# A change to a kernel

A Trainium2 kernel in Tile for eight cores. Each change is traced through the code before it is run; then its result is given, and at the end why.

## The inputs

From the reference program:

~~~python
kernel_name = 'mk_recurrent_d1_jaxref_r8_1aa4d4'
_drawn_inputs = setup_float32
def setup_float32(seed: int=0):
    np.random.seed(seed)
    _w = jnp.asarray
    def _L0_attn_setup():
        import jax, jax.numpy as jnp
        import numpy as np
        DIM = 128
        DIM_HEADS = 128
        HEADS = 8
        DHEAD = DIM_HEADS // HEADS
        EPS = 1e-06
        def _l2norm(t, axis=-1):
            n = jnp.sqrt(jnp.sum(t * t, axis=axis, keepdims=True))
            return t / jnp.maximum(n, 1e-12)
        key = jax.random.key(0)
        k1, k2, k3 = jax.random.split(key, 3)
        x = jax.random.normal(k1, (8, 512, DIM), dtype=jnp.float32)
        norm_weight = jnp.ones((DIM,), dtype=jnp.float32)
        w_qkv = jax.random.normal(k2, (3 * DIM_HEADS, DIM), dtype=jnp.float32) * (1.0 / np.sqrt(DIM))
        temperature = jnp.zeros((HEADS, 1, 1), dtype=jnp.float32)
        w_out = jax.random.normal(k3, (DIM, DIM_HEADS), dtype=jnp.float32) * (1.0 / np.sqrt(DIM_HEADS))
        return {'x': x, 'norm_weight': norm_weight, 'w_qkv': w_qkv, 'temperature': temperature, 'w_out': w_out}
    _L0_attn_in = _L0_attn_setup()
    def _L0_ffn_setup():
        import jax, jax.numpy as jnp
        import numpy as np
        B, S, D, E, F = (2, 256, 128, 8, 512)
        key = jax.random.key(0)
        ks = jax.random.split(key, 4)
        return {'hidden_states': jax.random.normal(ks[0], (B, S, D), dtype=jnp.float32), 'Wr': jax.random.normal(ks[1], (D, E), dtype=jnp.float32) * (1.0 / np.sqrt(D)), 'W1': jax.random.normal(ks[2], (E, D, F), dtype=jnp.float32) * (1.0 / np.sqrt(D)), 'b1': jnp.zeros((E, F), dtype=jnp.float32), 'W2': jax.random.normal(ks[3], (E, F, D), dtype=jnp.float32) * (1.0 / np.sqrt(F)), 'b2': jnp.zeros((E, D), dtype=jnp.float32)}
    _L0_ffn_in = _L0_ffn_setup()
    _d = {'L0_attn_x': _L0_attn_in['x'], 'L0_attn_norm_weight': _L0_attn_in['norm_weight'], 'L0_attn_w_qkv': _L0_attn_in['w_qkv'], 'L0_attn_temperature': _L0_attn_in['temperature'], 'L0_attn_w_out': _L0_attn_in['w_out'], 'L0_ffn_Wr': _L0_ffn_in['Wr'], 'L0_ffn_W1': _L0_ffn_in['W1'], 'L0_ffn_b1': _L0_ffn_in['b1'], 'L0_ffn_W2': _L0_ffn_in['W2'], 'L0_ffn_b2': _L0_ffn_in['b2']}
    _x0 = _d['L0_attn_x']
    _d['L0_attn_x'] = jax.random.normal(jax.random.fold_in(jax.random.key(0), 1), (2, 1024, 128), dtype=_x0.dtype)
    del _x0
    return _d
def setup_float32(seed=0):
    import zlib
    import numpy as np
    out = dict(_drawn_inputs(seed))
    spreads = {'L0_attn_norm_weight': (1.0, 0.6),
     'L0_attn_temperature': (0.0, 2.0),
     'L0_ffn_b1': (0.0, 0.8),
     'L0_ffn_b2': (0.0, 0.8)}
    factors = {}
    for name, (base, spread) in spreads.items():
        noise = np.random.default_rng([zlib.crc32(name.encode()), seed]).standard_normal(out[name].shape)
        drawn = base * np.exp(spread * noise) if base else spread * noise
        out[name] = jnp.asarray(drawn.astype(out[name].dtype))
    for name, factor in factors.items():
        out[name] = (out[name] * factor).astype(out[name].dtype)
    return out
def setup_inputs():
    return {k: jnp.asarray(v).astype(jnp.bfloat16) for k, v in setup_float32(0).items()}
~~~

## The kernel

This version passes the check below.

~~~python
from contextlib import ExitStack
import numpy as np
from concourse import bass, mybir
from concourse.libnrt import get_dma_mask_from_physical, logical_to_physical_core_id, PhysicalAddress
F32 = mybir.dt.float32
F16 = mybir.dt.float16
BF = mybir.dt.bfloat16
I32 = mybir.dt.int32
ACT = mybir.ActivationFunctionType
ALU = mybir.AluOpType
AX = mybir.AxisListType
ENG = mybir.EngineType
NE, FF, D, C = 8, 512, 128, 64
NS = NE * C
ROUNDS = 256 // C
FULL = int(np.float32(C).view(np.int32))
def input_shard_spec():
    return {"L0_attn_x": ("core_a", ("core_b", "hbm"), None)}
def kernel(tc, ins, outs):
    nc = tc.nc
    x, out = ins["L0_attn_x"], outs[0]
    wr, w1, w2 = ins["L0_ffn_Wr"], ins["L0_ffn_W1"], ins["L0_ffn_W2"]
    b1, b2 = ins["L0_ffn_b1"], ins["L0_ffn_b2"]
    wqkv, wout = ins["L0_attn_w_qkv"], ins["L0_attn_w_out"]
    nw, temp = ins["L0_attn_norm_weight"], ins["L0_attn_temperature"]
    V, S, G, T = nc.vector, nc.scalar, nc.gpsimd, nc.tensor
    with (
        tc.sbuf_pool(name="wk", bufs=1) as wk,
        tc.psum_pool(name="ps", bufs=8) as psp,
        tc.manual_schedule(engines={ENG.PE, ENG.Activation, ENG.DVE, ENG.Pool, ENG.SP}),
    ):
        def mm(o, l, r, **k):
            k.setdefault("start", True)
            k.setdefault("stop", True)
            T.matmul(o, lhsT=l, rhs=r, **k)
        def core(arm):
            first = arm.logical - arm.logical % 8
            return arm.logical % 8, lambda q: logical_to_physical_core_id(first + q, arm.node_id_4, trn_type="TRN2")
        def psum(shape, dt, name):
            return psp.tile(shape, dt, name=name, tag="ps")
        def sb(shape, dt, name):
            return wk.tile(shape, dt, name=name)
        x_sb = sb([128, 2, D], BF, "x_sb")
        wr_sb = sb([128, NE], BF, "wr_sb")
        wq_sb = sb([128, 3, D], BF, "wq_sb")
        wo_sb = sb([128, D], BF, "wo_sb")
        b1w = sb([128, FF], BF, "b1w")
        b2r = sb([128, D], BF, "b2r")
        nw_sb = sb([128, 1], BF, "nw_sb")
        tp_sb = sb([128, 1], BF, "tp_sb")
        w1_sb = [sb([128, 2, FF], BF, f"w1_{k}") for k in range(4)]
        w2_sb = [sb([128, 2, 4, D], BF, f"w2_{k}") for k in range(4)]
        def w1_load(k):
            nc.sync.dma_start(out=w1_sb[k][:], in_=w1[2 * k:2 * k + 2].rearrange("e d f -> d e f"))
        def w2_load(k, h=None):
            if h is None:
                nc.sync.dma_start(out=w2_sb[k][:], in_=w2[2 * k:2 * k + 2].rearrange("e (p c) d -> p e c d", c=4))
            else:
                nc.sync.dma_start(out=w2_sb[k][:, h], in_=w2[2 * k + h].rearrange("(p c) d -> p c d", c=4))
        nc.sync.dma_start(out=x_sb[:], in_=x.rearrange("o (p j) d -> p (o j) d", j=2))
        nc.sync.dma_start(out=wr_sb[:], in_=wr[:, :])
        nc.sync.dma_start(out=wq_sb[:], in_=wqkv.rearrange("(p t) c -> p t c", t=3))
        w1_load(0)
        w1_load(1)
        nc.sync.dma_start(out=b1w[64:72, :], in_=b1[:, :])
        nc.sync.dma_start(out=b1w[96:104, :], in_=b1[:, :])
        w1_load(2)
        w1_load(3)
        w2_load(0)
        nc.sync.dma_start(out=wo_sb[:], in_=wout[:, :])
        NP = 34
        gall = sb([128, 4, NP], F32, "gall")
        every = sb([128, 8, 2 * D], BF, "every")
        ident = sb([128, 128], BF, "ident")
        ones = sb([128, 128], BF, "ones")
        nones = sb([128, 128], BF, "nones")
        cm = sb([128, 128], BF, "cm")
        tri = sb([128, 128], BF, "tri")
        one = sb([1, 1], F32, "one")
        ee = sb([128, 1], F32, "ee")
        ev = sb([128, 2, 2], F32, "ev")
        base = sb([1, 2, NE], BF, "base")
        G.iota(base[:], pattern=[[0, 2], [-256, NE]], base=2048, channel_multiplier=0, allow_small_or_imprecise_dtypes=True)
        V.memset(one[:], 1.0)
        V.memset(ident[:], 1.0)
        G.affine_select(out=ident[:], in_=ident[:], compare_op=ALU.is_equal, fill=0.0, base=0,
                        pattern=[[-1, 128]], channel_multiplier=1)
        G.dma_start(out=nw_sb[:], in_=nw.rearrange("(p o) -> p o", o=1))
        for g in range(2):
            G.dma_start(out=b1w[32 * g:32 * g + 8, :], in_=b1[:, :])
        V.memset(tri[:], -1.0)
        V.memset(cm[:], 1.0 / 128.0)
        V.memset(ones[:], 1.0)
        V.memset(nones[:], -1.0)
        V.memset(ee[:], 2.718281828459045)
        V.memset(ev[:], -0.5)
        V.memset(every[:, 1:6, :], 0.0)
        far = sb([128, NP], F32, "far")
        V.memset(far[:], 0.0)
        warm = sb([1, 1], F32, "warm")
        S.activation(warm[:], one[:], ACT.Gelu)
        S.mul(b2r[:], ones[:], 0.0)
        S.mul(every[:, 6:8, :], ones[:, 0:1].broadcast_to([128, 512]).rearrange("p (r f) -> p r f", r=2), 0.0)
        G.affine_select(out=tri[:], in_=tri[:], compare_op=ALU.is_ge, fill=0.0, base=-1,
                        pattern=[[1, 128]], channel_multiplier=-1)
        tv = temp[:, :, 0]
        G.dma_start(out=tp_sb[:], in_=bass.AP(tensor=tv.tensor, offset=tv.offset, ap=[[1, 8], [0, 16], [1, 1]]))
        eb8 = sb([128, 8, 1], F32, "eb8")
        eb = sb([128, 8, C], BF, "eb")
        V.reduce_sum(eb8[:, :, 0], ident[:].rearrange("p (g r) -> p r g", g=4)[:, 0:8, :], axis=AX.X)
        own = sb([128, 2, 1], F32, "own")
        V.reduce_sum(own[:, :, 0], ident[:].rearrange("p (a b j) -> p b a j", b=2, j=16), axis=AX.XY)
        V.tensor_scalar(far[:, 0:32].rearrange("p (b j) -> p b j", b=2), own[:].broadcast_to([128, 2, 16]), 1e14, -1e14,
                        ALU.mult, ALU.add)
        st = sb([128, 2, 6], F32, "st")
        mv = sb([128, 2, 2], F32, "mv")
        var = mv[:, :, 1]
        pp = psum([128, 2, NE], F32, "p_p")
        pxT = psum([128, 256], F32, "p_xT")
        pw = psum([128, NE], F32, "p_w")
        mm(pp[:], ones[0:1, :], base[:], stop=False)
        pk = psum([128, 512], F32, "p_keep")
        def keep(n):
            mm(pk[:, 0:n], ones[:], ones[:, 0:1].broadcast_to([128, n]))
        for n in (512, 512, 256, 128):
            keep(n)
        for j in range(2):
            mm(pxT[:, j * 128:(j + 1) * 128], x_sb[:, j, :], ident[:])
            V.bn_stats(st[:, j, :], x_sb[:, j, :])
        keep(256)
        mm(pw[:], cm[:], wr_sb[:])
        keep(256)
        keep(256)
        xT = sb([128, 256], BF, "xT")
        S.copy(xT[:], pxT[:])
        S.copy(eb[:], eb8[:].broadcast_to([128, 8, C]))
        nwf = sb([128, 1], F32, "nwf")
        S.copy(nwf[:], nw_sb[:])
        for j in range(2):
            V.bn_aggr(mv[:, j, :], st[:, j, :])
        vv = sb([128, 2, 2], F32, "vv")
        V.tensor_scalar(vv[:, 1, :], var, 1.0 + 1e-6, 1e-11, ALU.mult, ALU.add)
        wrc = sb([128, 2, NE], BF, "wrc")
        wrf = sb([128, NE], F32, "wrf")
        V.tensor_tensor(wrc[:, 0, :], wr_sb[:], pw[:], ALU.subtract)
        V.tensor_tensor(wrf[:], wr_sb[:], pw[:], ALU.subtract)
        r2 = sb([128, 2], F32, "r2")
        V.reciprocal(r2[:], vv[:, 1, :])
        V.tensor_tensor(wrc[:, 1, :], wrf[:], wrc[:, 0, :], ALU.subtract)
        rs = sb([128, 2, 2], F32, "rs")
        G.tensor_scalar(vv[:, 0, :], var, 1e-5, None, ALU.add)
        G.tensor_tensor(rs[:], vv[:], ev[:], ALU.pow)
        ion = sb([128, NE, C], F16, "ion")
        G.iota(ion[:], pattern=[[-256, NE], [-1, C]], base=2048, channel_multiplier=0, allow_small_or_imprecise_dtypes=True)
        exchanges = ExitStack()
        cc = exchanges.enter_context(tc.collective(replica_groups=[list(range(8))], shared_outs=[gall[:, 0:3, :], every[:]], sems=3))
        tpf = sb([128, 1], F32, "tpf")
        G.tensor_copy(tpf[:], tp_sb[:])
        et = sb([128, 1], F32, "et")
        G.tensor_tensor(et[:], ee[:], tpf[:], ALU.pow)
        xc = sb([128, 2, D], BF, "xc")
        xr = sb([128, 2, D], BF, "xr")
        for j in range(2):
            V.tensor_scalar(xc[:, j, :], x_sb[:, j, :], mv[:, j, 0:1], None, ALU.subtract)
        pwT = psum([128, 3, D], F32, "p_wT")
        for t in range(3):
            mm(pwT[:, t, :], wq_sb[:, t, :], ident[:])
        pl = psum([128, 2, NE], F32, "p_l")
        for j in range(2):
            for i in range(2):
                mm(pl[:, j, :], xT[:, j * 128:(j + 1) * 128], wrc[:, i, :], start=i == 0, stop=i == 1)
        keep(512)
        keep(128)
        mx = sb([128, 2, 1], F32, "mx")
        V.tensor_scalar(xr[:, 0, :], xc[:, 0, :], r2[:, 0:1], None, ALU.mult)
        V.reduce_max(mx[:, :, 0], pl[:], axis=AX.X)
        V.tensor_scalar(xr[:, 1, :], xc[:, 1, :], r2[:, 1:2], None, ALU.mult)
        pg = psum([128, 128], F32, "p_gram")
        for j in range(2):
            mm(pg[:], xc[:, j, :], xr[:, j, :], start=j == 0, stop=j == 1)
        wT = sb([128, 3 * D], BF, "wT")
        wTv = wT[:].rearrange("c (p t) -> c t p", t=3)
        S.mul(wTv[:, :, 0:86], pwT[:, :, 0:86], nwf[:])
        gram = sb([128, 128], BF, "gram")
        S.copy(gram[:], pg[:])
        mask = sb([128, 2, NE], BF, "mask")
        V.tensor_tensor(mask[:], pl[:], mx[:].broadcast_to([128, 2, NE]), ALU.is_equal)
        lc = sb([128, 2, NE], F32, "lc")
        S.copy(lc[:], pl[:])
        keep(96)
        mm(pp[:], tri[:], mask[:], start=False, stop=False)
        mm(pp[:, 1, :], nones[:], mask[:, 0, :], start=False)
        pct = psum([128, NE], F32, "p_ct")
        for j in range(2):
            mm(pct[:], ones[:], mask[:, j, :], start=j == 0, stop=j == 1)
        pxc = psum([128, 256], BF, "p_xcT")
        for j in range(2):
            T.transpose(pxc[:, j * 128:(j + 1) * 128], xc[:, j, :], ident[:])
        pt1 = [psum([128, 128], F32, f"p_t1{t}") for t in range(2)]
        for t in (1, 0):
            mm(pt1[t][:], gram[:], wT[:, t * D:(t + 1) * D])
        xcT = sb([128, 256], BF, "xcT")
        S.copy(xcT[:], pxc[:])
        xn = sb([128, 2, D], BF, "xn")
        for j in range(2):
            V.tensor_scalar(xn[:, j, :], xc[:, j, :], rs[:, 0, j:j + 1], None, ALU.mult)
        cd = sb([128, 2, NE], F32, "cd")
        code = sb([128, 2], F32, "code")
        for j in range(2):
            V.tensor_tensor_reduce(out=cd[:, j, :], in0=pp[:, j, :], in1=mask[:, j, :], scale=1.0, scalar=0.0,
                                   op0=ALU.mult, op1=ALU.max, accum_out=code[:, j:j + 1])
        flag = sb([1, 1], F32, "flag")
        V.reduce_max(flag[:], pct[0:1, :], axis=AX.X)
        phs = {}
        def banks(phs):
            for q in range(2):
                for g in range(4):
                    h, cp = g // 2, g % 2
                    r = slice(32 * g, 32 * g + 8)
                    mm(phs[h, cp][:, q, :], b1w[r, 2 * cp + q::4], eb[r, 4 * h:4 * h + 4, :], start=q == 0, stop=False)
        for h in range(2):
            for cp in range(2):
                phs[h, cp] = psum([128, 2, 256], F32, f"ph{h}{cp}")
        banks(phs)
        oh = sb([128, 2, NS], BF, "oh")
        ionf = ion[:].rearrange("p e c -> p (e c)")
        def one_hot(h, j):
            s = slice(h * 256, h * 256 + 256)
            V.tensor_scalar(oh[:, j, s], ionf[:, s], code[:, j:j + 1], None, ALU.is_equal)
        t1k = sb([128, 128], BF, "t1k")
        S.copy(t1k[:], pt1[1][:])
        S.mul(wTv[:, :, 86:128], pwT[:, :, 86:128], nwf[:])
        sq = sb([128, 2, D], BF, "sq")
        one_hot(0, 0)
        for t in range(2):
            V.tensor_tensor(sq[:, t, :], wT[:, t * D:(t + 1) * D], pt1[t][:], ALU.mult)
        S.copy(b2r[0:1, 0:1], sq[0:1, 0, 0:1])
        nc.sync.dma_start(out=b2r[0:NE, :], in_=b2[:, :])
        w2_load(1)
        w2_load(2)
        for h in range(2):
            w2_load(3, h)
        one_hot(0, 1)
        one_hot(1, 0)
        def gather(ps, o_, h, js=range(2)):
            for j in js:
                mm(ps[:], xn[:, j, :], o_[:, j, h * 256:(h + 1) * 256], start=j == 0, stop=j == 1)
        pS = psum([128, NP], F32, "p_s")
        for g in range(4):
            r = slice(32 * g, 32 * g + 32)
            mm(pS[r, 0:32], wT[:, r], t1k[:, r])
        psel = [psum([128, 256], F32, f"p_sel{h}") for h in range(2)]
        gather(psel[0], oh, 0, [0])
        for t in range(2):
            mm(pS[:, 32 + t:33 + t], sq[:, t, :], ones[:, 0:1])
        gather(psel[0], oh, 0, [1])
        pay = gall[:, 3, :]
        V.tensor_tensor(pay, pS[:], far[:], ALU.add)
        one_hot(1, 1)
        xs = sb([128, NS], BF, "xs")
        S.copy(xs[:, 0:256], psel[0][:])
        ly = sb([128, 2, NE], F32, "ly")
        for j in range(2):
            V.tensor_scalar(ly[:, j, :], lc[:, j, :], mx[:, j, :], rs[:, 0, j:j + 1], ALU.subtract, ALU.mult)
        th = sb([128, 2, NE], F32, "th")
        ht = sb([128, 2, 4, 256], BF, "ht")
        def up(ph, ht_, xs_, h, cp):
            for q in range(2):
                c = 2 * cp + q
                for e in range(4 * h, 4 * h + 4):
                    s = slice((e - 4 * h) * C, (e - 4 * h) * C + C)
                    mm(ph[:, q, s], w1_sb[e // 2][:, e % 2, c::4], xs_[:, e * C:e * C + C], start=False,
                       stop=q == 1 and e % 4 == 3)
            S.activation(ht_[:, h, 2 * cp:2 * cp + 2, :], ph[:], ACT.Gelu)
        gather(psel[1], oh, 1)
        S.copy(xs[:, 256:512], psel[1][:])
        pv = psum([128, 256], F32, "p_v")
        mm(pv[:], wT[:, 2 * D:3 * D], xcT[:])
        vT = sb([128, 256], BF, "vT")
        S.activation(th[:], ly[:], ACT.Tanh, scale=0.5)
        V.tensor_copy(vT[:], pv[:])
        dn = sb([128, 2, NE], F32, "dn")
        V.tensor_scalar(dn[:], th[:], -1.0, 1.0, ALU.mult, ALU.add)
        V.reciprocal(dn[:], dn[:])
        up(phs[0, 0], ht, xs, 0, 0)
        up(phs[0, 1], ht, xs, 0, 1)
        for arm in tc.SwitchCoreId([ENG.Pool], n=128):
            r, phys = core(arm)
            def near(d):
                return phys(r // 4 * 4 + (r + d) % 4)
            for d in range(1, 4):
                pa = PhysicalAddress.from_phys(near(d), node_id=arm.node_id_4)
                cc.remote_dma(gall[:, d - 1, :], pay, remote_sem=cc.sems[0], pid=pa.pnc, routing_id=pa.rid,
                              dma_engine_mask=get_dma_mask_from_physical(near(0), near(d)))
            n = sum(bin(get_dma_mask_from_physical(near(-d), near(0))).count("1") for d in range(1, 4))
            cc.wait_inc(cc.sems[0], n, acquire=[gall[:, 0:3, :]])
        accd = sb([128, 2, D], BF, "accd")
        G.memset(accd[:], 0.0)
        def transposed(po_, o_, q):
            for k in range(2):
                for j in range(2):
                    T.transpose(po_[:, k, j, :], o_[:, j, (2 * q + k) * 128:(2 * q + k + 1) * 128], ident[:])
        oht = sb([128, 4, 2, 128], BF, "oht")
        woT = sb([128, D], BF, "woT")
        poh = psum([128, 4, 2, 128], BF, "p_oh")
        for q in range(2):
            transposed(poh[:, 2 * q:2 * q + 2], oh, q)
        for cp in range(2):
            up(phs[1, cp], ht, xs, 1, cp)
        pwo = psum([128, D], BF, "p_wo")
        T.transpose(pwo[:], wo_sb[:], ident[:])
        val = nc.values_load(flag[0:1, 0:1].bitcast(I32), min_val=0,
                             max_val=2**31 - 1, skip_runtime_bounds_check_because="only compared with zero")
        ex = sb([128, 2, NE], F32, "ex")
        pm = sb([128, 2], F32, "pm")
        cf = sb([128, 2], F32, "cf")
        gs = sb([128, NP], F32, "gs")
        n2 = sb([128, 2], F32, "n2")
        rn = sb([128, 2], F32, "rn")
        V.reduce_sum(gs[:, 32:34], gall[:, :, 32:34].rearrange("p r f -> p f r"), axis=AX.X)
        V.tensor_scalar(n2[:], gs[:, 32:34], 1e-24, None, ALU.max)
        G.tensor_tensor(rn[:], n2[:], ev[:, 0, :], ALU.pow)
        V.reduce_sum(gs[:, 0:32], gall[:, :, 0:32].rearrange("p r f -> p f r"), axis=AX.X)
        V.tensor_scalar(gs[:, 0:32], gs[:, 0:32], et[:], 0.5, ALU.mult, ALU.mult)
        V.tensor_copy(oht[:, 0:2], poh[:, 0:2])
        rk = sb([128, 32], F32, "rk")
        V.transpose(rk[:], rn[:, 1:2].broadcast_to([128, 32]))
        V.scalar_tensor_tensor(ex[:], th[:], 1.0, dn[:], ALU.add, ALU.mult)
        sim = sb([128, 32], F32, "sim")
        smx = sb([128, 1], F32, "smx")
        V.tensor_tensor_reduce(out=sim[:], in0=gs[:, 0:32], in1=rk[:], scale=rn[:, 0:1], scalar=-3e38, op0=ALU.mult,
                               op1=ALU.max, accum_out=smx[:])
        S.copy(woT[:], pwo[:])
        tt = sb([128, 32], F32, "tt")
        S.activation(tt[:], sim[:], ACT.Tanh, bias=smx[:], scale=-1.0)
        V.tensor_copy(oht[:, 2:4], poh[:, 2:4])
        dd = sb([128, 32], F32, "dd")
        V.tensor_scalar(dd[:], tt[:], 1.0, None, ALU.add)
        V.reduce_sum(pm[:], ex[:], axis=AX.X)
        V.reciprocal(dd[:], dd[:])
        V.reciprocal(pm[:], pm[:])
        hp = sb([128, 2], F32, "hp")
        ex2 = sb([128, 32], F32, "ex2")
        sm = sb([128, 1], F32, "sm")
        V.scalar_tensor_tensor(ex2[:], tt[:], -1.0, dd[:], ALU.add, ALU.mult, accum_out=sm[:])
        V.tensor_scalar(hp[:], pm[:], 0.5, None, ALU.mult)
        V.reciprocal(sm[:], sm[:])
        V.tensor_tensor(cf[:], hp[:], rs[:, 1, :], ALU.mult)
        at = sb([128, 32], BF, "at")
        V.tensor_scalar(at[:], ex2[:], sm[:], None, ALU.mult)
        y = sb([128, 4, D], BF, "y")
        def down(po, ht_, k):
            for c in range(-1, 4):
                for h in range(2):
                    s = (2 * k + h) % 4 * C
                    if c < 0:
                        mm(po[h * 64:h * 64 + 64, :], eb[:, 2 * k + h, :], b2r[:], stop=False)
                    else:
                        mm(po[h * 64:h * 64 + 64, :], ht_[:, k // 2, c, s:s + C], w2_sb[k][:, h, c, :], start=False, stop=c == 3)
        po = []
        acc = []
        for k in range(4):
            po.append(psum([128, D], F32, f"po{k}"))
            down(po[k], ht, k)
            S.copy(y[:, k, :], po[k][:])
        acc = [psum([128, D], F32, f"acc{j}") for j in range(2)]
        for k in range(3):
            for j in range(2):
                mm(acc[j][:], oht[:, k, j, :], y[:, k, :], start=k == 0, stop=False)
        for j in range(2):
            mm(acc[j][:], oht[:, 3, j, :], y[:, 3, :], start=False)
        p1 = psum([128, 128], F32, "p_t1")
        for g in range(4):
            s = slice(32 * g, 32 * g + 32)
            mm(p1[s, :], at[s, :], woT[s, :])
        t1 = sb([128, 128], BF, "t1")
        V.tensor_copy(t1[:], p1[:])
        p3 = [psum([128, D], F32, f"p_so{j}") for j in range(2)]
        for j in range(2):
            mm(p3[j][:], vT[:, j * 128:(j + 1) * 128], t1[:])
        def finish(acc, p3, tz, az, g, o):
            for j in range(2):
                S.activation(tz[:, j, :], acc[j][:], ACT.Tanh, scale=hp[:, j:j + 1])
            S.mul(az[:], acc[1][:], cf[:, 1:2])
            V.scalar_tensor_tensor(tz[:, 0, :], tz[:, 0, :], 1.0, acc[0][:], ALU.add, ALU.mult)
            V.scalar_tensor_tensor(tz[:, 1, :], tz[:, 1, :], 1.0, az[:], ALU.add, ALU.mult)
            V.scalar_tensor_tensor(g[:, 0, :], p3[0][:], cf[:, 0:1], tz[:, 0, :], ALU.mult, ALU.mult)
            V.tensor_tensor(g[:, 1, :], p3[1][:], tz[:, 1, :], ALU.mult)
            for j in range(2):
                V.tensor_add(o[:, j, :], g[:, j, :], x_sb[:, j, :])
        def results(n):
            return (sb([128, 2, D], F32, f"tz{n}"), sb([128, D], F32, f"az{n}"), sb([128, 2, D], BF, f"g{n}"),
                    sb([128, 2, D], BF, f"o{n}"))
        res = results("")
        finish(acc, p3, *res)
        code_r = sb([128, 2], F32, "code_r")
        oh_r = sb([128, 2, NS], BF, "oh_r")
        xs_r = sb([128, NS], BF, "xs_r")
        ht_r = sb([128, 2, 4, 256], BF, "ht_r")
        oht_r = sb([128, 4, 2, 128], BF, "oht_r")
        y_r = sb([128, 4, D], BF, "y_r")
        with tc.If(val > FULL):
            V.tensor_copy(code_r[:], code[:])
            with tc.For_i(1, ROUNDS, 1):
                V.tensor_scalar(code_r[:], code_r[:], float(C), None, ALU.add)
                for j in range(2):
                    V.tensor_scalar(oh_r[:, j, :], ionf[:], code_r[:, j:j + 1], None, ALU.is_equal)
                for h in range(2):
                    pg = psum([128, 256], F32, f"p_g{h}_r")
                    gather(pg, oh_r, h)
                    V.tensor_copy(xs_r[:, h * 256:h * 256 + 256], pg[:])
                phr = {(h, cp): psum([128, 2, 256], F32, f"ph{h}{cp}_r") for h in range(2) for cp in range(2)}
                banks(phr)
                for h in range(2):
                    for cp in range(2):
                        up(phr[h, cp], ht_r, xs_r, h, cp)
                for q in range(2):
                    pr = psum([128, 2, 2, 128], BF, f"p_oh{q}_r")
                    transposed(pr, oh_r, q)
                    V.tensor_copy(oht_r[:, 2 * q:2 * q + 2], pr[:])
                for k in range(4):
                    pr = psum([128, D], F32, f"po{k}_r")
                    down(pr, ht_r, k)
                    S.copy(y_r[:, k, :], pr[:])
                for j in range(2):
                    pr = psum([128, D], F32, f"acc{j}_i")
                    for k in range(4):
                        mm(pr[:], oht_r[:, k, j, :], y_r[:, k, :], start=k == 0, stop=k == 3)
                    V.tensor_add(accd[:, j, :], accd[:, j, :], pr[:])
            acc_r = [psum([128, D], F32, f"acc{j}_r") for j in range(2)]
            p3_r = [psum([128, D], F32, f"p_so{j}_r") for j in range(2)]
            for j in range(2):
                mm(acc_r[j][:], ident[:], accd[:, j, :], stop=False)
                for k in range(4):
                    mm(acc_r[j][:], oht[:, k, j, :], y[:, k, :], start=False, stop=k == 3)
                mm(p3_r[j][:], vT[:, j * 128:(j + 1) * 128], t1[:])
            finish(acc_r, p3_r, *res)
        ov = out.rearrange("b t d -> (b t d)").rearrange("(r p f) -> p r f", r=8, p=128)
        def send(o):
            of = o[:].rearrange("p j d -> p (j d)")
            nc.sync.dma_start(out=ov[:, 0, :], in_=of)
            for arm in tc.SwitchCoreId([ENG.Pool], n=128):
                r, phys = core(arm)
                if r:
                    pa = PhysicalAddress.from_phys(phys(0), node_id=arm.node_id_4)
                    cc.remote_dma(every[:, r, :], of, remote_sem=cc.sems[1 + r // 4], pid=pa.pnc, routing_id=pa.rid,
                                  dma_engine_mask=get_dma_mask_from_physical(phys(r), phys(0)))
                else:
                    for half in range(2):
                        n = sum(bin(get_dma_mask_from_physical(phys(q), phys(0))).count("1")
                                for q in range(max(1, half * 4), half * 4 + 4))
                        cc.wait_inc(cc.sems[1 + half], n, acquire=[every[:, half * 4:half * 4 + 4, :]])
        send(res[3])
        exchanges.close()
        nc.sync.dma_start(out=ov[:, 1:4, :], in_=every[:, 1:4, :])
        nc.sync.dma_start(out=ov[:, 4:8, :], in_=every[:, 4:8, :])
~~~

## The check

Each version is built for the chip and then run in the instruction-level simulator with its race detector on. The run must end, and the outputs must be finite and agree with the reference within bounds. A version can fail by a data race, a semaphore race, a deadlock, NaN or inf, wrong values, a read of memory that it has not written, or a refusal by the build. The simulator fills memory that was never written with NaN and refuses most reads of bytes that still belong to an earlier tile. Tile gives a tile its slot at its first write; tiles of one tag take their slots in the order in which the code first writes them, while other ready work may be reordered; a deadlock over slots is found when the kernel is built. The race detector takes semaphore waits and drains, with what follows from them, as order. Queue order serves between TensorE's matmuls and transposes, except in the row-tile case below; on another engine it does not order a compute instruction's write after an earlier compute instruction's read, whatever the distance. It also counts as data races, when nothing orders them, two engines on one PSUM bank and 32-partition quadrant, reads included; two matmuls from different row tiles of one tiling mode into one bank and quadrant; and two Pool instructions in which different Q7 cores both read or both write the same 16 partitions, the cores being counted from each operand's start partition. A wait on an engine's compute instruction covers its earlier compute instructions. Most reads of SBUF or PSUM bytes last written under another tensor's name are refused, padding included.

## Change 1, to the kernel above

~~~diff
--- before.py
+++ after.py
@@ -68,6 +68,7 @@
         w1_load(3)
         w2_load(0)
         nc.sync.dma_start(out=wo_sb[:], in_=wout[:, :])
+        w2_load(1, 0)
         NP = 34
         gall = sb([128, 4, NP], F32, "gall")
         every = sb([128, 8, 2 * D], BF, "every")
@@ -236,7 +237,7 @@
             V.tensor_tensor(sq[:, t, :], wT[:, t * D:(t + 1) * D], pt1[t][:], ALU.mult)
         S.copy(b2r[0:1, 0:1], sq[0:1, 0, 0:1])
         nc.sync.dma_start(out=b2r[0:NE, :], in_=b2[:, :])
-        w2_load(1)
+        w2_load(1, 1)
         w2_load(2)
         for h in range(2):
             w2_load(3, h)
@@ -315,11 +316,9 @@
         pm = sb([128, 2], F32, "pm")
         cf = sb([128, 2], F32, "cf")
         gs = sb([128, NP], F32, "gs")
-        n2 = sb([128, 2], F32, "n2")
         rn = sb([128, 2], F32, "rn")
         V.reduce_sum(gs[:, 32:34], gall[:, :, 32:34].rearrange("p r f -> p f r"), axis=AX.X)
-        V.tensor_scalar(n2[:], gs[:, 32:34], 1e-24, None, ALU.max)
-        G.tensor_tensor(rn[:], n2[:], ev[:, 0, :], ALU.pow)
+        G.tensor_scalar(rn[:], gs[:, 32:34], 1e-24, -0.5, ALU.max, ALU.pow)
         V.reduce_sum(gs[:, 0:32], gall[:, :, 0:32].rearrange("p r f -> p f r"), axis=AX.X)
         V.tensor_scalar(gs[:, 0:32], gs[:, 0:32], et[:], 0.5, ALU.mult, ALU.mult)
         V.tensor_copy(oht[:, 0:2], poh[:, 0:2])
@@ -330,9 +329,26 @@
         smx = sb([128, 1], F32, "smx")
         V.tensor_tensor_reduce(out=sim[:], in0=gs[:, 0:32], in1=rk[:], scale=rn[:, 0:1], scalar=-3e38, op0=ALU.mult,
                                op1=ALU.max, accum_out=smx[:])
+        tt = sb([128, 32], F32, "tt")
+        y = sb([128, 4, D], BF, "y")
+        def down(po, ht_, k):
+            for c in range(-1, 4):
+                for h in range(2):
+                    s = (2 * k + h) % 4 * C
+                    if c < 0:
+                        mm(po[h * 64:h * 64 + 64, :], eb[:, 2 * k + h, :], b2r[:], stop=False)
+                    else:
+                        mm(po[h * 64:h * 64 + 64, :], ht_[:, k // 2, c, s:s + C], w2_sb[k][:, h, c, :], start=False, stop=c == 3)
+        po = []
+        for k in range(4):
+            po.append(psum([128, D], F32, f"po{k}"))
+            down(po[k], ht, k)
+        for k in range(2):
+            S.copy(y[:, k, :], po[k][:])
         S.copy(woT[:], pwo[:])
-        tt = sb([128, 32], F32, "tt")
         S.activation(tt[:], sim[:], ACT.Tanh, bias=smx[:], scale=-1.0)
+        for k in range(2, 4):
+            S.copy(y[:, k, :], po[k][:])
         V.tensor_copy(oht[:, 2:4], poh[:, 2:4])
         dd = sb([128, 32], F32, "dd")
         V.tensor_scalar(dd[:], tt[:], 1.0, None, ALU.add)
@@ -348,21 +364,6 @@
         V.tensor_tensor(cf[:], hp[:], rs[:, 1, :], ALU.mult)
         at = sb([128, 32], BF, "at")
         V.tensor_scalar(at[:], ex2[:], sm[:], None, ALU.mult)
-        y = sb([128, 4, D], BF, "y")
-        def down(po, ht_, k):
-            for c in range(-1, 4):
-                for h in range(2):
-                    s = (2 * k + h) % 4 * C
-                    if c < 0:
-                        mm(po[h * 64:h * 64 + 64, :], eb[:, 2 * k + h, :], b2r[:], stop=False)
-                    else:
-                        mm(po[h * 64:h * 64 + 64, :], ht_[:, k // 2, c, s:s + C], w2_sb[k][:, h, c, :], start=False, stop=c == 3)
-        po = []
-        acc = []
-        for k in range(4):
-            po.append(psum([128, D], F32, f"po{k}"))
-            down(po[k], ht, k)
-            S.copy(y[:, k, :], po[k][:])
         acc = [psum([128, D], F32, f"acc{j}") for j in range(2)]
         for k in range(3):
             for j in range(2):
~~~

### Trace

1. Hunks in order.
 - Sync queue: `w2_load(1, 0)` is added after `wo_sb`, filling `w2_sb[1][:, 0]`.
 - Later, `w2_load(1)` becomes `w2_load(1, 1)`, filling `w2_sb[1][:, 1]`.
 - `n2` goes. Pool now computes `rn` in one `G.tensor_scalar` with `ALU.max`, `ALU.pow`, from `gs[:, 32:34]`.
 - `tt`, `y`, `down` and the four `po` tiles (tag "ps") move up. ScalarE order becomes y0, y1, woT, tanh, y2, y3.
 - The old block goes, with `acc = []`.

2. Do the two w2 loads together cover the tile? For h=0, the destination `w2_sb[1][:, 0]` is [128, 4, 128] and the source `w2[2]` rearranged with c=4 is [128, 4, 128]. For h=1 the source is `w2[3]`. The former single load put expert 2k+e in slot e, so the contents are identical. The halves are disjoint bytes. `down(po[1], ht, 1)` reads h=0 and h=1, and Tile tracks each DMA writer. The early load has no predecessor on those bytes. Covered.

3. Does the early load disturb another transfer on the sync queue? It follows `wo_sb` and precedes the b2 load, which waits for `S.copy(b2r[0:1, 0:1], ...)`. No DMA reads what another wrote here. It only issues sooner, and its partition span is 128 as for k=3.

4. Is the new Pool instruction legal and equal? Both operands are SBUF fp32, [128, 2], with two immediates. The Pool engine already runs `G.tensor_scalar(vv[:, 0, :], ...)` and `G.tensor_tensor(..., ALU.pow)`, so form and operation each occur, although immediate pow does not occur in this combination. The Trainium skill does not say that pow is barred there; this remains a small risk. Value: max(s, 1e-24) to the power -0.5; 1e-24 is a normal fp32 and the bound gives 1e12, finite. For s > 0 it is the same as the old pair. `ev[:, 0, :]` held -0.5, the same exponent.

5. Ordering around `rn`. Writer of the input: `V.reduce_sum(gs[:, 32:34], ...)`, cross-engine, so Tile inserts a wait. Next on VectorE is `V.reduce_sum(gs[:, 0:32], ...)`, then the scaling of `gs[:, 0:32]`. Could these race with Pool's read? Columns 0 to 31 and 32 to 33 share no byte. `V.transpose(rk[:], rn[:, 1:2]...)` and `scale=rn[:, 0:1]` wait on Pool. Pool's neighbour `G.memset(accd[:], 0.0)` and the new instruction both start at partition 0, so each Q7 core keeps its own 16 partitions.

6. PE stream. Between the old and new positions of `down` stand only VectorE and ScalarE lines. The next PE work after `T.transpose(pwo[:], ...)` is still down 0 to 3, then acc. The PE order is therefore unchanged.

7. Slots, eight banks. First writes in order: ph00, ph01, ph10, ph11, pS, psel0, psel1, pv, poh, pwo, po0..po3, acc0, acc1, p_t1, p_so0, p_so1. At po0 the live tiles are poh and pwo; the ph tiles end with Gelu, pS with the `pay` add, psel with the `xs` copies, pv with `vT`. All those readers come before the moved block on their engines. With po0..po3 the live count is 6, and acc0, acc1 make 8. p_t1 needs one more: `V.tensor_copy(oht[:, 2:4], poh[:, 2:4])` frees poh, and the y and woT copies free the others, none depending on p_t1.

8. Cycle through ScalarE? y0 waits for down 0, which needs `ht`, `w2_sb[0]`, `eb`, `b2r`, none from woT or tt. y1 likewise, with `w2_sb[1]`. woT then waits for pwo, already transposed. Tanh waits for `sim` and `smx`, from VectorE, where nothing before them reads y or po. VectorE's `dd` waits for tanh, which waits for y1: finite. The b2 DMA depends on an earlier ScalarE copy. No loop closes.

9. Bank conflicts. ScalarE reads po0 while PE writes po1..po3, each a separate bank; VectorE reads poh in its own bank. The two 64-partition halves of a po have K=128, so they differ by column tile, with zero regions per quadrant; each half starts with its own `start=True`, as before.

10. Names. `acc` is bound by `acc = [psum(...)...]` before use; `down`, `y` and `tt` are bound before use, and the If body finds `down`. No line reads `n2` any more. `y[:, k, :]` is written for k=0..3 before acc reads it.

11. Weighing: no fault emerges. The riskiest new access is Pool's fused max/pow, whose producer is ordered by Tile and whose byte range is disjoint from the following VectorE writes. The ScalarE reordering is closed by the PE stream needing neither woT nor tt before acc. The forecast is a pass.

Verdict before the run: it passes the check (chance of passing: 88 in 100).

### Result

The version was refused by the build.

~~~text
AssertionError: tensor_scalar on nc.gpsimd: op0=max and op1=pow must each be one of bypass, add, subtract, mult, max, min, is_equal, is_gt, is_ge, is_le, is_lt, the Pool engine's TENSOR_SCALAR op set (neuron-cc: NCC_IXCG966 "Instruction engine check failed (Pool)"; a bit-vector op pair is a Vector-engine-only form there, NCC_IBIR766). not_equal and the bit-vector ops run on nc.vector.tensor_scalar; divide, pow, mod and abs_max on neither engine's tensor_scalar
~~~

## Trying a fix

The assertion refuses `tensor_scalar` on `nc.gpsimd` with op0=max and op1=pow. Max is in the printed Pool list; pow is not, and the message allows it on neither engine's `tensor_scalar`. The line is `G.tensor_scalar(rn[:], gs[:, 32:34], 1e-24, -0.5, ALU.max, ALU.pow)`, put in by the change. Step 4 called this combination a small risk but let it pass: the existing `G.tensor_scalar(vv[:, 0, :], ...)` uses only add, and both existing Pool pow lines are `G.tensor_tensor`. A repair has to supply the exponent as a tensor. Keeping max on Pool and raising `rn` in place with `ev[:, 0, :]`, which holds -0.5, preserves both aims: no VectorE step between the norm sums and Pool, and no `n2`. No other printed `tensor_scalar` uses pow.

~~~diff
--- before.py
+++ after.py
@@ -319,5 +319,6 @@
         rn = sb([128, 2], F32, "rn")
         V.reduce_sum(gs[:, 32:34], gall[:, :, 32:34].rearrange("p r f -> p f r"), axis=AX.X)
-        G.tensor_scalar(rn[:], gs[:, 32:34], 1e-24, -0.5, ALU.max, ALU.pow)
+        G.tensor_scalar(rn[:], gs[:, 32:34], 1e-24, None, ALU.max)
+        G.tensor_tensor(rn[:], rn[:], ev[:, 0, :], ALU.pow)
         V.reduce_sum(gs[:, 0:32], gall[:, :, 0:32].rearrange("p r f -> p f r"), axis=AX.X)
         V.tensor_scalar(gs[:, 0:32], gs[:, 0:32], et[:], 0.5, ALU.mult, ALU.mult)
~~~

Max alone is in the Pool set, and the `tensor_tensor` pow form already builds with `ev`. The new risk is the in-place pair on `rn`: Tile orders the second instruction after the first, and both start at partition 0, so each Q7 core keeps its partitions. VectorE readers wait for the second. The refusal may have hidden a slot fault from the moved `down`, but six live banks plus `acc0` and `acc1` make eight, and every release is reachable. A pass is expected. Chance of passing: 90 in 100.

The patched version passed the check.

The run confirms that the build accepts max alone in Pool's `tensor_scalar`, followed by pow in `tensor_tensor`, and that the in-place write of `rn` passes the check; the patched version was not run on a chip. The patch cures the fault for the check. It gives up only the fusion into one instruction. The try says that a repair has to supply the exponent as a tensor; that holds only for a repair that keeps pow, since a reciprocal and a square root need no exponent. The split load and the moved `down` block pass with it, though no run tested either alone.

## Why change 1 failed

An instruction form on an engine has its own op set, and an op that passes in one form is not thereby allowed in another. For this case the rule comes from the build's message alone. Before the change the exponent -0.5 reached Pool as a tensor, in `ev`, filled by `V.memset(ev[:], -0.5)`, and VectorE did the clamp into `n2`, so Pool had only the power to compute.

On a chip. The build refuses this version, so no program exists and nothing reaches a chip.

The trace in hindsight. Step 4 went wrong. It assumed that because "form and operation each occur" on Pool, their combination is legal. In the kernel before the change every Pool pow, for `rs`, `et` and `rn`, is a `G.tensor_tensor` whose exponent or base is a memset tile. That pattern was the printed clue: the kernel fills `ev` and `ee` with constants to feed pow as a tensor operand, although an immediate would be shorter. Step 11, which named that instruction the riskiest new access, weighed only its ordering and byte range and forecast a pass.

In step 7 the slot sequence leaves out the earlier "ps" tiles. Its count of six live banks, and eight with `acc0` and `acc1`, fits the patched version, whose PSUM code is that of the failing one.

To carry over. When a change puts an operation into a `tensor_scalar`, check each op against the set that this engine's `tensor_scalar` accepts, which by the message holds pow on neither Pool nor VectorE; the same op passing in `tensor_tensor` proves nothing, and constant tiles feeding `ALU.pow` are a hint that the immediate form is barred.
